# A change to a kernel

A Trainium2 kernel in raw Bass. Each change is traced through the code before it is run; then its result is given, and at the end why.

## The inputs

From the reference program:

~~~python
kernel_name = 'mk_perceiver_d2_seqx_r8_b15bf7'
~~~

The reference program's inputs, by name, type and shape:

~~~text
x: float32 [1, 64, 128]
ctx_1024: float32 [1, 6272, 128]
L0_xattn_Wq: float32 [128, 128]
L0_xattn_bq: float32 [128]
L0_xattn_Wk: float32 [128, 128]
L0_xattn_bk: float32 [128]
L0_xattn_Wv: float32 [128, 128]
L0_xattn_bv: float32 [128]
L0_xattn_Wo: float32 [128, 128]
L0_xattn_bo: float32 [128]
L0_attn_Wq: float32 [16, 64, 128]
L0_attn_bq: float32 [16, 64]
L0_attn_Wk: float32 [16, 64, 128]
L0_attn_bk: float32 [16, 64]
L0_attn_Wv: float32 [16, 64, 128]
L0_attn_bv: float32 [16, 64]
L0_attn_proj: float32 [1024, 128]
L0_ffn_router_w: float32 [128, 8]
L0_ffn_w1: float32 [8, 128, 128]
L0_ffn_w2: float32 [8, 128, 128]
L0_ffn_shared_gate_up: float32 [128, 256]
L0_ffn_shared_down: float32 [128, 128]
L0_ffn_shared_gate_w: float32 [128, 1]
L1_xattn_Wq: float32 [128, 128]
L1_xattn_bq: float32 [128]
L1_xattn_Wk: float32 [128, 128]
L1_xattn_bk: float32 [128]
L1_xattn_Wv: float32 [128, 128]
L1_xattn_bv: float32 [128]
L1_xattn_Wp: float32 [128, 128]
L1_xattn_bp: float32 [128]
L1_xattn_q_gamma: float32 [8]
L1_xattn_q_beta: float32 [8]
L1_xattn_k_gamma: float32 [8]
L1_xattn_k_beta: float32 [8]
L1_attn_qkv_w: float32 [384, 128]
L1_attn_qkv_b: float32 [384]
L1_attn_proj_w: float32 [128, 128]
L1_attn_proj_b: float32 [128]
L1_ffn_gate_w: float32 [128, 32]
L1_ffn_shared_gate_w: float32 [128, 256]
L1_ffn_shared_up_w: float32 [128, 256]
L1_ffn_shared_down_w: float32 [256, 128]
L1_ffn_routed_gate_w: float32 [32, 128, 256]
L1_ffn_routed_up_w: float32 [32, 128, 256]
L1_ffn_routed_down_w: float32 [32, 256, 128]
~~~

## The kernel

This version passes the check below. Parts that the changes do not touch are left out, as marked.

~~~python
from contextlib import ExitStack
import numpy as np
import concourse.bass as bass
from concourse import mybir
F32 = mybir.dt.float32
F32R = mybir.dt.float32r
U32 = mybir.dt.uint32
ALU = mybir.AluOpType
ACT = mybir.ActivationFunctionType
AX = mybir.AxisListType.X
P = 128
T = 64
D = 128
S = 6272
H = 16
DH = D // H
NG = 4
HG = H // NG
GC = HG * DH
GQ = HG * T
NT = S // P
BT = 4
NB = -(-NT // BT)
CW = BT * P
AUG = DH + 1
SH = 16
SD = 64
NP_ = SH // 2
E0, E1 = 8, 32
F0, F1 = 128, 256
EW = 3 * F1
EPS = 1e-5
XSCALE = DH ** -0.5
QROWS = 3 * GC
COPIES = P // GC
KC = [(0, 2), (2, 4), (4, 7), (7, 10), (10, NB)]
CTX_PIECES = [0, 512, 1536, 3072, 4608, S]
KEYS_AHEAD = 6
KEY_COPIES = (0, 1, 0)
SHIFT_ROWS = (3, 7)
HALF = P // 2
STEPS_OF_GROUP = [[0]] + [[b, b + 1] for b in range(1, NB, 2)]
PROBS = 3
MAX_BANKS = (4, 5, 7)
ACC = 6
def pair_bank(k):
    return 4 + 2 * (k % 2)
def slot_list():
    out = [("shift", 0, 0)]
    for g in range(1, NG):
        out.append(("max", g, 0))
        if g > 1:
            out.append(("shift", g - 1, 0))
        out += [("max", g, k) for k in range(1, NB)]
    return out + [("shift", NG - 1, 0)]
SLOTS = slot_list()
EARLY_SLOTS = 2
def slots_of_steps():
    out, at = [], EARLY_SLOTS
    for n in range(NG * len(STEPS_OF_GROUP)):
        front, back = (0, 2) if n == 0 else (1, 1)
        out.append(([s for s in range(at, at + front) if s < len(SLOTS)],
                    [s for s in range(at + front, at + front + back) if s < len(SLOTS)]))
        at += front + back
    return out
STEP_SLOTS = slots_of_steps()
def uses(slots):
    return sum(2 if slot[0] == "max" else 1 for slot in slots)
MADE_OF_LAYER = NB + len(SLOTS)
READS_OF_LAYER = NB + uses(SLOTS)
def bank(s, p=0):
    return MAX_BANKS[(uses(SLOTS[:s]) + p) % 3]
def made(l, s):
    return l * MADE_OF_LAYER + NB + s
def reads_before(l, s):
    return l * READS_OF_LAYER + NB + uses(SLOTS[:s])
def score_bank(B):
    g, i = B // NB % NG, B % NB
    first = B - i
    return (2 * (first % 2), 2 - 2 * (first % 2), 4)[i % 3] if g + 1 == NG else 2 * (B % 2)
def score_user(B):
    return max((b for b in range(B - B % (NG * NB), B) if score_bank(b) == score_bank(B)), default=None)
STEPS = 2 * (NB + 1)
DONE = {"out": 4, "ln1": 6, "qk": 10, "v": 14, "probs": 16, "z": 16, "ln2": 18, "ffn": 24, "h": STEPS, "ln3": STEPS}
ACT_DONE = {"ln1": 4, "v": 10, "exp": 10, "ln2": 16, "ffn": 18, "ln3": STEPS}
HI_DONE = {"scores": 3, "z": 5, "h": 9, "y": 11}
def v_schedule(c):
    done = [0, 0, 1, 1, 2, 2] + [2 + min(6, -(-2 * n // 3)) + max(0, 3 * (n - 8) // 4) for n in range(NB)] + [NB - LAST_V]
    at = c + KEYS_AHEAD
    return range(done[at - 1] if at else 0, done[at] if c + 1 < NB else NB - LAST_V)
LAST_V = 2
def v_bank(l, c):
    if l == 0 or c >= NB - LAST_V:
        return 2 + c % 2
    return c if c < 4 else 1 + (c - 1) % 3
def v_user(l, c):
    return max((b for b in range(c) if v_bank(l, b) == v_bank(l, c)), default=None)
def width(c):
    return min(CW, S - c * CW)
def tiles(i):
    return min(BT, NT - i * BT)
HE_CHUNKS = [(0, 2), (2, 8), (8, 16), (16, 24), (24, E1)]
FIRST = [("wk0", P, D), ("bk0", P, 1)]
EARLY = [("wv0", P, D), ("wq0x3", P, NG * QROWS), ("bq0x3", QROWS, NG), ("wo0", P, D)]
LATE = [("wqa", P, SH * SD), ("wka", P, SH * SD), ("wva", P, SH * SD), ("proja", P, NP_ * D),
        ("bqa", P, NP_), ("bka", P, NP_), ("bva", P, SH),
        ("w1", P, (E0 + 2) * F0), ("w2", P, E0 * D), ("sdown0", P, D), ("router0", P, E0 + 1)]
CONST = [("ident", P, P), ("avg", P, P), ("sel", P, 2 * AUG), ("fold", P, T), ("hmask", QROWS, HG),
         ("headmask", P, H), ("causal", P, T), ("iota", P, E1), ("cos", T, DH), ("sin", T, DH),
         ("qgb", QROWS, 2), ("kgb", P, 2), ("x", T, D)]
ROWS = [("bv0", T, D), ("bo0", T, D), ("bv1", T, D), ("bp1", T, D), ("bproj1", T, D), ("bqkv1", T, 3 * D)]
# ... lines 112 to 114 left out
PACKS = {"first": FIRST, "early": EARLY, "late": LATE, "const": CONST, "rows": ROWS, "small1": SMALL1, "raw1": RAW1, "tail1": TAIL1}
def words(pack):
    return sum(w for _, _, w in PACKS[pack])
NEAR = (3 * S - words("tail1")) // EW
assert (E1 - NEAR) * EW <= words("first") + words("early") + words("late")
def perceiver(nc, ctxT, packs, experts, out):
    with ExitStack() as ctx:
        def sb(name, shape, dt=F32):
            return ctx.enter_context(nc.sbuf_tensor(name, shape, dt))
        def sem(name):
            return ctx.enter_context(nc.semaphore(name))
        ps = ctx.enter_context(nc.psum_tensor("ps", [P, 8, 512], F32))
# ... lines 127 to 129 left out
        qst = sb("qst", [P, NG, GQ], F32R)
# ... lines 131 to 134 left out
        rows = sb("rows", [T, words("rows")])
        small1 = sb("small1", [P, words("small1")])
        wk1c = sb("wk1c", [P, D])
        wq1c = sb("wq1c", [P, D])
        qgb1 = sb("qgb1", [P, 2])
        spread = sb("spread", [P, P])
        qsel = sb("qsel", [P, COPIES + 1])
        bk1c = sb("bk1c", [P, 1])
        bk1g = sb("bk1g", [P, 1])
        bq1c = sb("bq1c", [P, 1])
# ... lines 145 to 159 left out
        view = {}
# ... lines 161 to 169 left out
        ident = view["ident"]
        yT = yT2[:, 0:T]
        x = view["x"]
        flat = prob.rearrange("p a b -> p (a b)")
        scratch = flat[:, 2048:3072]
        q_a, q_b, q_d, q_n = (scratch[:, k * GQ:(k + 1) * GQ] for k in range(4))
# ... lines 176 to 178 left out
        s1_km = sa_q[:, 0:GQ]
        s1_v = sa_k[0:T, 0:H * AUG].rearrange("p (h a) -> p h a", a=AUG)
        SL = (E0 + 2) // 2
        f0_sig, f0_h, f0_hT = (flat[:, k * SL * F0:(k + 1) * SL * F0] for k in range(3))
        vflat = vaug.rearrange("p t h a -> p (t h a)")
        f1_mask, f1_x, f1_h1 = (vflat[:, k * E1 * T:(k + 1) * E1 * T].rearrange("p (e q) -> p e q", e=E1) for k in range(3))
        f1_he = (f1_x, f1_h1)
        f1_u, f1_sig, f1_h = (flat[0:T, k * 2 * F1:(k + 1) * 2 * F1].rearrange("p (w f) -> p w f", w=2) for k in range(3))
        f1_hT, y2, f1_row = flat[:, 1536:1792], flat[:, 1792:1920], flat[:, 1920:1984]
        def expert(e):
            return arena[:, e * EW:(e + 1) * EW] if e < NEAR else w0[:, (e - NEAR) * EW:(e - NEAR + 1) * EW]
        in_pack = {n: sem("in_" + n) for n in PACKS}
        in_ctx = [sem(f"in_ctx{i}") for i in range(len(CTX_PIECES) - 1)]
# ... lines 192 to 204 left out
        q_ready = sem("q_ready")
# ... lines 206 to 219 left out
        ln_y = sem("ln_y")
        ln_ps = sem("ln_ps")
        ln_yT = sem("ln_yT")
        once = {}
        def nth(tag):
            return int(tag[2:]) + 1
        def ev(name):
            if name not in once:
                once[name] = sem(name)
            return once[name]
        block = ctx.enter_context(nc.Block())
        @block.sync
        def _(sp):
            def load(pack):
                t, at = base[pack]
                rmax = max(r for _, r, _ in PACKS[pack])
                sp.dma_start(t[0:rmax, at:at + words(pack)], packs[pack][0:rmax, :]).then_inc(in_pack[pack], 16)
            def stack(l, g, k):
                G = NG * l + g
                b0, b1 = KC[k]
                a, b = b0 * CW, min(b1 * CW, S)
                sp.wait_ge(k_split, l * NB + min(b1, NB))
                if G >= 2:
                    sp.wait_ge(scores_done, NB * (G - 2) + b1)
                else:
                    sp.wait_ge(ones_set, G + 1)
                for c, low in enumerate(KEY_COPIES):
                    sp.dma_start(kst[c:P:COPIES, G % 2, a:b].bitcast(F32),
                                 (klo if low else khi)[g * GC:(g + 1) * GC, a:b]).then_inc(in_stack[G % 2][k], 16)
            def load_experts(i, e0, e1):
                t, at = (arena, e0 * EW) if e0 < NEAR else (w0, (e0 - NEAR) * EW)
                sp.dma_start(t[:, at:at + (e1 - e0) * EW], experts[:, e0 * EW:e1 * EW]).then_inc(in_exp[i], 16)
            def ctx_piece(i):
                a, b = CTX_PIECES[i], CTX_PIECES[i + 1]
                sp.dma_start(ctx_sb[:, a:b], ctxT[:, a:b]).then_inc(in_ctx[i], 16)
# ... lines 255 to 293 left out
        def _(pool):
            cols = kst[:, 0, :].bitcast(F32)
            nc.gpsimd.memset(cols[:, 0:2 * S // 3], 1.0)
            pool.wait_ge(ln_y, 1)
            nc.gpsimd.memset(cols[:, 2 * S // 3:S], 1.0).then_inc(ones_set, 1)
            pool.wait_ge(ones_set, 1)
            nc.gpsimd.memset(vaug[:, :, :, DH], 1.0).then_inc(v_ones, 1)
            pool.wait_ge(v_ones, 1)
            pool.wait_ge(q_ready, 1)
            nc.gpsimd.memset(kst[:, 1, :].bitcast(F32), 1.0).then_inc(ones_set, 1)
            pool.wait_ge(ones_set, 2)
            pool.wait_ge(av_done, NG * NB)
            nc.gpsimd.memset(flat[:, 0:1024], 0.0).then_inc(ev("qbd_zero"), 1)
            pool.wait_ge(ev("qbd_zero"), 1)
            for p in range(2):
                nc.gpsimd.memset(qst[p * HALF:p * HALF + GC, :, p * P + T:(p + 1) * P].bitcast(F32),
                                 0.0).then_inc(ev("shift_zero"), 1)
                pool.wait_ge(ev("shift_zero"), p + 1)
            for c in range(NB):
                a, b = c * CW, c * CW + width(c)
                pool.wait_ge(k_rstd, c + 1)
                nc.gpsimd.tensor_tensor(klo[:, a:b], klo[:, a:b], khi[:, a:b], ALU.mult).then_inc(k_scaled, 1)
        @block.scalar
        def _(act):
            n = [0]
            def link(ins):
                n[0] += 1
                ins.then_inc(act_step, 1)
                act.wait_ge(act_step, n[0])
            act.dma_start(consts[:, :], packs["const"]).then_inc(in_pack["const"], 16)
            nc.scalar.preload_act_table_set("natural_log_exp_and_others")
            def v_out(l, c):
                k = tiles(c)
                act.wait_ge(v_proj, l * NB + c + 1)
                nc.scalar.activation(vaug[:, BT * c:BT * c + k, :, 0:DH],
                                     ps[:, v_bank(l, c), 0:k * D].rearrange("p (t h d) -> p t h d", t=k, h=H),
                                     ACT.Copy).then_inc(v_set, 1)
            def keys0(c):
                a, b = c * CW, c * CW + width(c)
                act.wait_ge(k_proj, c + 1)
                nc.scalar.activation(khi[:, a:b].bitcast(F32R), ps[:, c % 2, 0:width(c)], ACT.Identity,
                                     bias=view["bk0"]).then_inc(k_full, 1)
            key_step = [0]
            def keys_until(n):
                for step in range(key_step[0], n):
                    c = step // 2
                    if step % 2 == 0 and c < NB:
                        a, b = c * CW, c * CW + width(c)
                        act.wait_ge(k_proj, NB + c + 1)
                        nc.scalar.activation(klo[:, a:b], ps[:, c % 2, 0:width(c)], ACT.Identity, bias=bk1g[:, 0:1],
                                             scale=view["kgb"][:, 0:1])
                        nc.scalar.activation(khi[:, a:b], ps[:, c % 2, 0:width(c)], ACT.Square,
                                             bias=bk1c[:, 0:1]).then_inc(k_sq, 1)
                    if step % 2 and c >= 1:
                        v = (c - 1) % 2
                        a, b = (c - 1) * CW, (c - 1) * CW + width(c - 1)
                        act.wait_ge(k_var, c)
                        link(nc.scalar.activation(khi[:, a:b], ps[:, 2 + v, 0:b - a], ACT.Ln, bias=eps_col[:, 0:1]))
                        nc.scalar.activation(khi[:, a:b], khi[:, a:b], ACT.Exp, scale=-0.5).then_inc(k_rstd, 1)
                    key_step[0] = step + 1
            def exps(l):
                for g in range(NG):
                    for i in range(NB):
                        G = NG * l + g
                        B = G * NB + i
                        if B >= PROBS:
                            act.wait_ge(av_done, B - PROBS + 1)
                        act.wait_ge(scores_done, B + 1)
                        b0, w = score_bank(B), tiles(i) * P
                        nc.scalar.activation(prob[:, B % PROBS, :].rearrange("p (u c) -> p u c", u=2)[:, :, 0:w],
                                             ps[:, b0:b0 + 2, 0:w], ACT.Exp, scale=XSCALE).then_inc(exp_done, 1)
                        if g == 0 and i == 0:
                            for v in range(NB - LAST_V, NB):
                                v_out(l, v)
            def norm_std(tag):
                act.wait_ge(ln_var, nth(tag))
                link(nc.scalar.activation(lnv[:, 0:1], mv[:, 1:2], ACT.Ln, bias=eps_col[0:T, 0:1]))
                nc.scalar.activation(rstd[:, 0:1], lnv[:, 0:1], ACT.Exp, scale=-0.5).then_inc(ln_std, 1)
            act.wait_ge(ev("eps_set"), 1)
            norm_std("ln0")
            act.wait_ge(in_pack["first"], 16)
            for c in range(-KEYS_AHEAD, NB):
                if c + KEYS_AHEAD < NB:
                    keys0(c + KEYS_AHEAD)
                for v in v_schedule(c):
                    v_out(0, v)
            exps(0)
            act.wait_ge(ev("l1_weights"), 1)
            for s in range(2):
                for k in range(len(KC)):
                    act.wait_ge(in_stack[s][k], 48 * 2)
            keys_until(ACT_DONE["ln1"])
            norm_std("ln1")
            keys_until(ACT_DONE["v"])
            act.wait_ge(ev("sa0_shifted"), 1)
            nc.scalar.activation(sa_s[:], sa_s[:], ACT.Exp, scale=SD ** -0.5).then_inc(ev("sa0_exp"), 1)
            keys_until(ACT_DONE["exp"])
            act.wait_ge(ev("sa0_v"), 1)
            nc.scalar.activation(sa_v[0:T, :], ps[0:T, 4:6, :].rearrange("p a b -> p (a b)"),
                                 ACT.Copy).then_inc(ev("sa0_vs"), 1)
            keys_until(ACT_DONE["ln2"])
            norm_std("ln2")
            keys_until(ACT_DONE["ffn"])
            nc.scalar.preload_act_table_set("exp_and_others")
            act.wait_ge(ev("ffn0_negmax"), 1)
            nc.scalar.activation(stat[:, 0:E0], ps[:, 6, 0:E0], ACT.Exp, bias=stat[:, 8:9], accum_out=stat[:, 9:10])
            nc.scalar.activation(stat[:, 10:11], ps[:, 6, E0:E0 + 1], ACT.Tanh, scale=0.5).then_inc(ev("ffn0_exp"), 1)
            act.wait_ge(ev("ffn0_hidden"), 1)
            nc.scalar.activation(f0_sig[:], ps[:, 4:6, :].rearrange("p a b -> p (a b)")[:, 0:SL * F0],
                                 ACT.Tanh, scale=0.5).then_inc(ev("ffn0_sig"), 1)
# ... lines 404 to 407 left out
            v_out(1, 0)
            act.wait_ge(ev("q1_ps"), 1)
            nc.scalar.activation(q_n[:, 0:T], ps[:, 6, 0:T], ACT.Square, bias=bq1c[:, 0:1]).then_inc(ev("q1_sq"), 1)
            act.wait_ge(ev("q1_var"), 1)
            link(nc.scalar.activation(q_n[:, T:2 * T], ps[:, 6, T:2 * T], ACT.Ln, bias=eps_col[:, 0:1]))
            nc.scalar.activation(q_n[:, T:2 * T], q_n[:, T:2 * T], ACT.Exp, scale=-0.5).then_inc(ev("q1_std"), 1)
            for c in range(1, NB - LAST_V):
                v_out(1, c)
            exps(1)
            norm_std("ln4")
            for u in range(2):
                half = sa_s[:, u * 4 * T:(u + 1) * 4 * T]
                act.wait_ge(ev("sa1_shifted"), u + 1)
                nc.scalar.activation(half, half, ACT.Exp, scale=DH ** -0.5).then_inc(ev("sa1_exp"), 1)
            act.wait_ge(ev("sa1_pT"), 2)
            nc.scalar.activation(sa_pT[0:T, 512:1024], ps[0:T, 4, :], ACT.Copy).then_inc(ev("sa1_pTs1"), 1)
            norm_std("ln5")
            nc.scalar.preload_act_table_set("exp_and_others")
            act.wait_ge(ev("top1"), 1)
            nc.scalar.activation(stat[0:T, 8:9], stat[0:T, 0:1], ACT.Tanh, scale=0.5).then_inc(ev("top1_tanh"), 1)
            act.wait_ge(ev("ffn1_shared"), 1)
            nc.scalar.activation(f1_sig[:, 1, :], ps[0:T, 5, 0:F1], ACT.Tanh, scale=0.5).then_inc(ev("shared_tanh"), 1)
            act.wait_ge(ev("top1_score"), 1)
            act.wait_ge(ev("ffn1_gu"), 1)
            nc.scalar.activation(f1_sig[:, 0, :], ps[0:T, 4, 0:F1], ACT.Tanh, scale=stat[0:T, 11:12]).then_inc(ev("ffn1_sig"), 1)
        @block.vector
        def _(dve):
            n = [0]
            def link(ins):
                n[0] += 1
                ins.then_inc(dve_step, 1)
                dve.wait_ge(dve_step, n[0])
            V = nc.vector
            def norm(tag, copies=1):
                link(V.bn_stats(st6[:, :], x))
                V.bn_aggr(mv[:, :], st6[:, :]).then_inc(ln_var, 1)
                dve.wait_ge(ln_var, nth(tag))
                dve.wait_ge(ln_std, nth(tag))
                V.tensor_scalar(y[:, :], x, mv[:, 0:1], rstd[:, 0:1], ALU.subtract, ALU.mult).then_inc(ln_y, 1)
                dve.wait_ge(ln_ps, nth(tag))
                V.tensor_copy(yT2[:, 0:copies * T].rearrange("p (c t) -> p c t", t=T),
                              ps[:, 7, 0:T].unsqueeze(1).to_broadcast([P, copies, T])).then_inc(ln_yT, 1)
            def stack_queries(rows):
                V.tensor_copy(q_b.bitcast(F32R), rows)
                link(V.tensor_scalar(q_a, rows, qsel[:, 2:3], None, ALU.mult))
                for h in range(HG):
                    r = slice(h * GC, (h + 1) * GC)
                    last = V.scalar_tensor_tensor(qst[r, :, h * T:(h + 1) * T], q_b[r, :].rearrange("p (g q) -> p g q", g=NG),
                                                  qsel[r, COPIES:COPIES + 1], q_a[r, :].rearrange("p (g q) -> p g q", g=NG),
                                                  ALU.mult, ALU.add)
                last.then_inc(q_ready, 1)
            def max_pair(l, k):
                dve.wait_ge(max_made, l * MADE_OF_LAYER + k + 1)
                V.tensor_reduce(mx[:, :, k], ps[:, pair_bank(k):pair_bank(k) + 2, 0:width(k)], AX, ALU.max).then_inc(max_read, 1)
            def max_slot(l, s):
                kind, g, k = SLOTS[s]
                dve.wait_ge(max_made, made(l, s) + 1)
                if kind == "max":
                    for p in range(2):
                        V.reduce_max(mx[:, p, k:k + 1], ps[:, bank(s, p), 0:width(k)], AX).then_inc(max_read, 1)
                    if k == NB - 1:
                        shift(reads_before(l, s) + 2)
                    return
                for p in range(2):
                    r, c = slice(p * HALF, p * HALF + GC), slice(p * P, (p + 1) * P)
                    V.tensor_tensor(qst[r, g, c], qst[r, g, c].bitcast(F32), ps[r, bank(s), 0:P],
                                    ALU.subtract).then_inc(shift_ready, 1)
                dve.wait_ge(shift_ready, 2 * (NG * l + g + 1))
                dve.sem_inc(max_read, 1)
            def shift(reads):
                dve.wait_ge(max_read, reads)
                link(V.tensor_reduce(mtop[:, :], mx[:, :, :], AX, ALU.max))
                hi, lo = (mhl[:, :, r] for r in SHIFT_ROWS)
                link(V.tensor_copy(hi.bitcast(F32R), mtop[:, :]))
                V.tensor_tensor(lo.bitcast(F32R), mtop[:, :], hi, ALU.subtract).then_inc(shift_cols, 1)
            def copy_acc(G):
                dve.wait_ge(av_done, NB * (G + 1))
                if G >= 1:
                    dve.wait_ge(o_ready, G)
                V.tensor_copy(avsb[:, :], ps[:, ACC, 0:GQ]).then_inc(acc_copied, 1)
            key_step = [0]
            def keys_until(n):
                for c in range(key_step[0], min(n, NB)):
                    a, b = c * CW, c * CW + width(c)
                    dve.wait_ge(k_scaled, c + 1)
                    V.tensor_scalar(khi[:, a:b].bitcast(F32R), klo[:, a:b], view["kgb"][:, 1:2], None,
                                    ALU.add).then_inc(k_full, 1)
                    dve.wait_ge(k_full, NB + c + 1)
                    V.scalar_tensor_tensor(klo[:, a:b], klo[:, a:b], view["kgb"][:, 1:2], khi[:, a:b],
                                           ALU.add, ALU.subtract).then_inc(k_split, 1)
                    key_step[0] = c + 1
            def split(c):
                a, b = c * CW, c * CW + width(c)
                dve.wait_ge(k_full, c + 1)
                V.scalar_tensor_tensor(klo[:, a:b], ps[:, c % 2, 0:width(c)], view["bk0"], khi[:, a:b],
                                       ALU.add, ALU.subtract).then_inc(k_split, 1)
            def cross(l):
                G0 = NG * l
                for k in range(NB):
                    if l == 0 and k + KEYS_AHEAD < NB:
                        split(k + KEYS_AHEAD)
                    max_pair(l, k)
                shift(reads_before(l, 0))
                for s in range(EARLY_SLOTS):
                    max_slot(l, s)
                for n, (front, back) in enumerate(STEP_SLOTS):
                    g, j = divmod(n, len(STEPS_OF_GROUP))
                    for s in front + back:
                        max_slot(l, s)
                    if j == 0 and g >= 1:
                        copy_acc(G0 + g - 1)
                    if l == 1 and g == NG - 1 and j == 1:
                        dve.wait_ge(ev("bias1_T"), 1)
                        V.tensor_copy(attT[:, :], ps[:, 7, 0:T]).then_inc(ev("bias1_Ts"), 1)
                        link(V.tensor_tensor(x, x, view["bp1"], ALU.add))
                        dve.wait_ge(ev("bias1_out"), 1)
                        link(V.tensor_tensor(x, ps[0:T, 7, D:2 * D], x, ALU.add))
                    if l == 0 and g == NG - 1 and j == 1:
                        dve.wait_ge(ev("l1_ps"), 1)
                        V.tensor_copy(wk1c[:, :], ps[:, 7, 0:D])
                        V.tensor_copy(bk1c[:, :], ps[:, 7, D:D + 1])
                        V.tensor_tensor(bk1g[:, :], ps[:, 7, D:D + 1], view["kgb"][:, 0:1], ALU.mult)
                        V.tensor_copy(bq1c[:, :], ps[:, 7, D + 1:D + 2])
                        V.tensor_copy(qgb1[0:QROWS, :], view["qgb"])
                        V.tensor_copy(qgb1[QROWS:P, :], ps[QROWS:P, 7, D + 2:D + 4]).then_inc(ev("l1_wk"), 1)
                        V.tensor_copy(wq1c[:, :], ps[:, 7, D + 4:2 * D + 4]).then_inc(ev("l1_weights"), 1)
                copy_acc(G0 + NG - 1)
            def cross_out(l, tag, bv=None, bo=None):
                dve.wait_ge(o_ready, NG * (l + 1))
                o = ps[0:T, ACC, GQ:GQ + H * AUG].rearrange("p (h a) -> p h a", a=AUG)
                link(V.reciprocal(stat[0:T, 0:H], o[:, :, DH]))
                att = y[:, :].rearrange("p (h a) -> p h a", a=DH)
                att_ins = V.tensor_tensor(att, o[:, :, 0:DH], stat[0:T, 0:H].unsqueeze(2).to_broadcast([T, H, DH]), ALU.mult)
                if bv is not None:
                    link(att_ins)
                    V.tensor_tensor(y[:, :], y[:, :], bv, ALU.add).then_inc(ev(f"{tag}_att"), 1)
                    link(V.tensor_tensor(x, x, bo, ALU.add))
                else:
                    att_ins.then_inc(ev(f"{tag}_att"), 1)
                dve.wait_ge(ev(f"{tag}_attps"), 1)
                V.tensor_copy(attT[:, :], ps[:, 6, 0:T]).then_inc(ev(f"{tag}_attT"), 1)
                dve.wait_ge(ev(f"{tag}_proj"), 1)
                link(V.tensor_tensor(x, ps[0:T, 6, 128:256], x, ALU.add))
            def shifted_scores(tag):
                s3 = sa_s[:].rearrange("p (j k) -> p j k", k=T)
                scores3 = ps[:, 6, :].rearrange("p (j k) -> p j k", k=T)
                dve.wait_ge(ev(f"{tag}_scores"), 1)
                link(V.tensor_reduce(stat[:, 0:8], scores3, AX, ALU.max))
                V.tensor_tensor(s3, scores3, stat[:, 0:8].unsqueeze(2).to_broadcast([P, 8, T]),
                                ALU.subtract).then_inc(ev(f"{tag}_shifted"), 1)
            def turned(tag, half):
                dve.wait_ge(ev(f"{tag}_pT"), half + 1)
                V.tensor_copy(sa_pT[0:T, half * 512:(half + 1) * 512], ps[0:T, 4 + half, :]).then_inc(ev(f"{tag}_pTs"), 1)
            V.memset(eps_col[:, :], EPS).then_inc(ev("eps_set"), 1)
            V.memset(qst[:, :, :].bitcast(F32), 0.0)
            V.memset(mhl[:, :, :], 0.0)
            dve.wait_ge(in_pack["const"], 16)
            V.memset(q_d, 0.0)
            V.tensor_reduce(q_n[:, 0:GC], ident.rearrange("p (g j) -> p j g", g=NG), AX, ALU.max)
            link(V.tensor_reduce(qsel[:, 0:COPIES], ident.rearrange("p (j c) -> p c j", c=COPIES), AX, ALU.max))
            V.tensor_copy(spread.rearrange("p (j c) -> p j c", c=COPIES),
                          q_n[:, 0:GC].unsqueeze(2).to_broadcast([P, GC, COPIES])).then_inc(ev("spread"), 1)
            V.tensor_reduce(mask4[:, :], view["headmask"].rearrange("p (g j) -> p j g", g=NG), AX, ALU.max)
            link(V.tensor_tensor(qsel[:, COPIES:], qsel[:, 0:1], qsel[:, 1:2], ALU.add))
            link(V.tensor_tensor(qsel[:, COPIES:], qsel[:, COPIES:], qsel[:, 2:3], ALU.subtract))
            norm("ln0")
            dve.wait_ge(in_pack["first"], 16)
            split(0)
            dve.wait_ge(in_pack["early"], 16)
            dve.wait_ge(ev("q0_ps"), 1)
            link(V.tensor_copy(q_n[:, T:T + 1], ps[:, 6, GQ + T:GQ + T + 1]))
            for g in range(NG):
                r = slice(g * GC, (g + 1) * GC)
                last = V.tensor_scalar(q_d[r, g * T:(g + 1) * T], ps[r, 6, GQ:GQ + T], q_n[r, T:T + 1], None, ALU.add)
            last.then_inc(ev("q0_n"), 1)
            dve.wait_ge(ev("q0_rows"), 1)
            stack_queries(ps[:, 6, 0:GQ])
            for c in range(1, KEYS_AHEAD):
                split(c)
            cross(0)
            dve.wait_ge(in_pack["rows"], 16)
            cross_out(0, "x0", view["bv0"], view["bo0"])
            norm("ln1")
# ... lines 591 to 597 left out
            V.tensor_tensor(sa_k[:].rearrange("p (j q) -> p j q", q=T), ps[:, 5, :].rearrange("p (j q) -> p j q", q=T),
                            view["bka"].unsqueeze(2).to_broadcast([P, NP_, T]), ALU.add).then_inc(ev("sa0_qk"), 1)
            keys_until(HI_DONE["scores"])
            shifted_scores("sa0")
# ... lines 602 to 649 left out
            V.tensor_copy(f0_hT[:, (SL - 1) * F0:(SL - 1) * F0 + T], ps[:, 6, 64:64 + T])
            V.tensor_copy(f0_hT[:, 0:(SL - 1) * F0], ps[:, 7, :]).then_inc(ev("ffn0_hTs"), 1)
            keys_until(HI_DONE["y"])
            V.memset(q_d, 0.0)
            dve.wait_ge(ev("ffn0_y"), 1)
            link(V.tensor_tensor(x, ps[0:T, 4, 0:D], x, ALU.add))
            norm("ln3")
            keys_until(NB)
            dve.wait_ge(ev("q1_std"), 1)
            link(V.scalar_tensor_tensor(q_n[:, 0:T], ps[:, 6, 0:T], bq1c[:, 0:1], q_n[:, T:2 * T], ALU.add, ALU.mult))
            for g in range(NG):
                r = slice(g * GC, (g + 1) * GC)
                last = V.tensor_scalar(q_d[r, g * T:(g + 1) * T], q_n[r, 0:T], qgb1[r, 0:1], qgb1[r, 1:2], ALU.mult, ALU.add)
            last.then_inc(ev("q1_n"), 1)
            dve.wait_ge(ev("shift_zero"), 2)
            dve.wait_ge(ev("q1_rows"), 1)
            stack_queries(ps[:, 6, GQ:2 * GQ])
            cross(1)
            cross_out(1, "x1")
            norm("ln4")
# ... lines 670 to 677 left out
            link(V.tensor_tensor(r2[:, :, half:DH], qk[:, :, 0:half],
                                 view["sin"][:, half:DH].unsqueeze(1).to_broadcast([T, 2 * H, half]), ALU.mult))
            V.tensor_tensor(s1_r[:, 0:2 * D], s1_r[:, 0:2 * D], s1_r[:, 2 * D:4 * D], ALU.add).then_inc(ev("sa1_rope"), 1)
            link(V.tensor_tensor(x, x, view["bproj1"], ALU.add))
            dve.wait_ge(ev("sa1_qkT"), 1)
            V.tensor_copy(attT[:, :], ps[:, 7, 0:T])
            V.tensor_tensor(s1_km.rearrange("p (j k) -> p j k", k=T), ps[:, 7, T:2 * T].unsqueeze(1).to_broadcast([P, HG, T]),
                            mask4[:, :].unsqueeze(2).to_broadcast([P, HG, T]), ALU.mult).then_inc(ev("sa1_qk"), 1)
            V.memset(s1_v[:, :, DH], 1.0)
            dve.wait_ge(ev("sa1_vps"), 1)
# ... lines 688 to 731 left out
            EC = 8
# ... lines 733 to 754 left out
            dve.wait_ge(ev("ffn1_out"), 1)
            V.tensor_tensor(x, ps[0:T, 4, 0:D], x, ALU.add).then_inc(ev("out_ready"), 1)
        @block.tensor
        def _(pe):
            mm = nc.tensor.matmul
            def one(out_, lhsT, rhs, start=True, stop=True):
                return mm(out_, lhsT, rhs, start=start, stop=stop, skip_group_check=True)
            key_step = [0]
            def keys_until(n):
                for step in range(key_step[0], n):
                    c = step // 2
                    if step % 2 == 0 and c < NB:
                        key_chunk(1, c, wk1c[:, :])
                    if step % 2 and c >= 1:
                        var_chunk(c - 1)
                    key_step[0] = step + 1
            def keep_busy(n, free=0):
                for _ in range(n):
                    one(ps[:, free, 0:2 * P], ident, view["sel"][:, 0:1].to_broadcast([P, 2 * P]))
            def yT_of(tag):
                pe.wait_ge(ln_y, nth(tag))
                nc.tensor.transpose(ps[:, 7, 0:T], y[:, :], ident[0:T, 0:T]).then_inc(ln_ps, 1)
                pe.wait_ge(ln_yT, nth(tag))
            def key_chunk(l, c, w):
                a, b = c * CW, c * CW + width(c)
                if l == 0:
                    for i in range(len(in_ctx)):
                        if CTX_PIECES[i] <= a < CTX_PIECES[i + 1]:
                            pe.wait_ge(in_ctx[i], 16)
                if c >= 2:
                    pe.wait_ge(k_split if l == 0 else k_sq, c - 1)
                one(ps[:, c % 2, 0:width(c)], w, ctx_sb[:, a:b]).then_inc(k_proj, 1)
            def var_chunk(c):
                a, b = c * CW, c * CW + width(c)
                pe.wait_ge(k_sq, c + 1)
                if c >= 2:
                    pe.wait_ge(k_rstd, c - 1)
                one(ps[:, 2 + c % 2, 0:width(c)], view["avg"], khi[:, a:b]).then_inc(k_var, 1)
            def v_chunk(l, c, w):
                if v_user(l, c) is not None:
                    pe.wait_ge(v_set, l * NB + v_user(l, c) + 1)
                for t in range(tiles(c)):
                    a = (BT * c + t) * P
                    last = one(ps[:, v_bank(l, c), t * D:(t + 1) * D], ctx_sb[:, a:a + P], w)
                last.then_inc(v_proj, 1)
            def stack_there(G, k):
                for j, (b0, b1) in enumerate(KC):
                    if b0 == k:
                        pe.wait_ge(in_stack[G % 2][j], 48 * (G // 2 + 1))
            def half_scores(G, k, banks):
                a, b = k * CW, k * CW + width(k)
                for p in range(2):
                    r = slice(p * HALF, (p + 1) * HALF)
                    last = one(ps[:, banks[p], 0:width(k)], qst[r, G % NG, p * P:(p + 1) * P], kst[r, G % 2, a:b])
                last.then_inc(max_made, 1)
            def max_pair(l, k):
                stack_there(NG * l, k)
                if k >= 2:
                    pe.wait_ge(max_read, l * READS_OF_LAYER + k - 1)
                half_scores(NG * l, k, (pair_bank(k), pair_bank(k) + 1))
            def max_slot(l, s):
                kind, g, k = SLOTS[s]
                G = NG * l + g
# ... lines 818 to 827 left out
            def scores(G, i):
                B = NB * G + i
# ... lines 830 to 846 left out
            def weighted(G, i):
                B = NB * G + i
# ... lines 849 to 860 left out
            def gather(G):
                g = G % NG
                pe.wait_ge(acc_copied, G + 1)
                for h in range(HG):
                    c = GQ + (HG * g + h) * AUG
                    last = one(ps[0:T, ACC, c:c + AUG], avsb[:, h * T:(h + 1) * T],
                               view["sel"][:, (h % 2) * AUG:(h % 2 + 1) * AUG], start=False)
                last.then_inc(o_ready, 1)
            def cross(l, wv):
                G0 = NG * l
                for s in range(EARLY_SLOTS):
                    max_slot(l, s)
                before = []
                for n, (front, back) in enumerate(STEP_SLOTS):
                    g, j = divmod(n, len(STEPS_OF_GROUP))
                    here = [(G0 + g, i) for i in STEPS_OF_GROUP[j]]
                    for s in front:
                        max_slot(l, s)
                    for G, i in here:
                        scores(G, i)
                    if n == 0:
                        for v in range(NB - LAST_V, NB):
                            v_chunk(l, v, wv)
                    for m, s in enumerate(back):
                        max_slot(l, s)
                        if l == 0 and n == 0:
                            if m == 0:
                                pe.wait_ge(v_set, NB - 1)
                            keep_busy(2, 3)
                    for G, i in before:
                        weighted(G, i)
                    if j == 1 and g >= 1:
                        gather(G0 + g - 1)
                    if l == 1 and g == NG - 1 and j == 1:
                        pe.wait_ge(max_read, 2 * READS_OF_LAYER)
                        nc.tensor.transpose(ps[:, 7, 0:T], view["bv1"], ident[0:T, 0:T]).then_inc(ev("bias1_T"), 1)
                    if l == 1 and g == NG - 1 and j == 2:
                        pe.wait_ge(ev("bias1_Ts"), 1)
                        one(ps[0:T, 7, D:2 * D], attT[:, :], view["wp1"]).then_inc(ev("bias1_out"), 1)
                    if l == 0 and g == NG - 1 and j == 1:
                        pe.wait_ge(in_pack["raw1"], 16)
                        pe.wait_ge(max_read, READS_OF_LAYER)
                        one(ps[:, 7, 0:D], view["wk1"], view["cen"])
                        one(ps[:, 7, D:D + 1], view["cen"], view["bk1"])
                        for q in range(NG):
                            one(ps[q * GC:(q + 1) * GC, 7, D + 1:D + 2], view["cen"][0:QROWS, 0:GC], view["bq1x3"][:, q:q + 1])
                        one(ps[QROWS:P, 7, D + 2:D + 4], ident[0:QROWS, 0:GC], view["qgb"])
                        one(ps[:, 7, D + 4:2 * D + 4], view["wq1"], view["cen"]).then_inc(ev("l1_ps"), 1)
                    before = here
                for G, i in before:
                    weighted(G, i)
                gather(G0 + NG - 1)
            def cross_out(w, tag):
                pe.wait_ge(ev(f"{tag}_att"), 1)
                nc.tensor.transpose(ps[:, 6, 0:T], y[:, :], ident[0:T, 0:T]).then_inc(ev(f"{tag}_attps"), 1)
                pe.wait_ge(ev(f"{tag}_attT"), 1)
                one(ps[0:T, 6, 128:256], attT[:, :], w).then_inc(ev(f"{tag}_proj"), 1)
            def causal_mask(bnk, heads=4):
                one(ps[:, bnk, 0:heads * T], ident, view["causal"].unsqueeze(1).to_broadcast([P, heads, T]), stop=False)
            def turn_probs(tag, ready, steps=0, busy=0):
                pe.wait_ge(ev(ready), 1)
                for j in range(8):
                    last = nc.tensor.transpose(ps[0:T, 4 + j // 4, (j % 4) * P:(j % 4 + 1) * P], sa_s[:, j * T:(j + 1) * T], ident)
                    if j % 4 == 3:
                        last.then_inc(ev(f"{tag}_pT"), 1)
                keys_until(steps)
                keep_busy(busy)
                pe.wait_ge(ev(f"{tag}_pTs"), 2)
            pe.wait_ge(in_pack["first"], 16)
            key_chunk(0, 0, view["wk0"])
            pe.wait_ge(in_pack["const"], 16)
            yT_of("ln0")
            pe.wait_ge(in_pack["early"], 16)
            for g in range(NG):
                r = slice(g * GC, (g + 1) * GC)
                one(ps[r, 6, GQ:GQ + T], view["wq0x3"][:, g * QROWS:g * QROWS + GC], yT[:, :])
            for g in range(NG):
                r = slice(g * GC, (g + 1) * GC)
                last = one(ps[r, 6, GQ + T:GQ + T + 1], ident[0:QROWS, 0:GC], view["bq0x3"][:, g:g + 1])
            last.then_inc(ev("q0_ps"), 1)
            for c in range(-KEYS_AHEAD, NB):
                if 0 < c + KEYS_AHEAD < NB:
                    key_chunk(0, c + KEYS_AHEAD, view["wk0"])
                if c == 1 - KEYS_AHEAD:
                    pe.wait_ge(ev("q0_n"), 1)
                    pe.wait_ge(ev("spread"), 1)
                    one(ps[:, 6, 0:GQ], spread[:, :], q_d).then_inc(ev("q0_rows"), 1)
                if c == 0:
                    pe.wait_ge(q_ready, 1)
                if c >= 0:
                    max_pair(0, c)
                for v in v_schedule(c):
# ... lines 953 to 1017 left out
            yT_of("ln3")
            one(ps[:, 6, 0:T], wq1c[:, :], yT[:, :]).then_inc(ev("q1_ps"), 1)
            pe.wait_ge(k_rstd, NB)
            v_chunk(1, 2, view["wv1"])
            pe.wait_ge(ev("q1_sq"), 1)
            one(ps[:, 6, T:2 * T], view["avg"], q_n[:, 0:T]).then_inc(ev("q1_var"), 1)
            v_chunk(1, 3, view["wv1"])
            v_chunk(1, 4, view["wv1"])
            pe.wait_ge(ev("q1_n"), 1)
            one(ps[:, 6, GQ:2 * GQ], spread[:, :], q_d).then_inc(ev("q1_rows"), 1)
            v_chunk(1, 5, view["wv1"])
            v_chunk(1, 6, view["wv1"])
            keep_busy(2)
            pe.wait_ge(q_ready, 2)
            for c in range(NB):
                max_pair(1, c)
                if c in (3, 7, 11, 12):
# ... lines 1035 to 1044 left out
            pe.wait_ge(in_pack["tail1"], 16)
            one(ps[0:T, 4, 0:2 * D], yT[:, :], view["wqkv1"][:, 0:2 * D], start=False).then_inc(ev("sa1_qkps"), 1)
            one(ps[0:T, 5, 0:D], yT[:, :], view["wqkv1"][:, 2 * D:3 * D], start=False).then_inc(ev("sa1_vps"), 1)
            causal_mask(6)
            keep_busy(1)
# ... lines 1050 to 1122 left out
def _constants():
# ... lines 1124 to 1130 left out
    c["cen3"] = np.concatenate([np.tile(cen[:, g * GC:(g + 1) * GC], (1, 3)) for g in range(NG)], axis=1)
# ... lines 1132 to 1138 left out
    c["iota"] = np.tile(np.arange(E1, dtype=np.float32), (P, 1))
# ... lines 1140 to 1146 left out
def _blocks(w, n):
    return w.reshape(n, P, -1).transpose(1, 0, 2).reshape(P, -1)
def _layout(i):
    a = dict(_constants())
    rep = lambda v: np.broadcast_to(v[None, :], (T, v.shape[0]))
    g3 = lambda w: np.concatenate([np.tile(w[:, g * GC:(g + 1) * GC], (1, 3)) for g in range(NG)], axis=1)
    b3 = lambda b: np.tile(b.reshape(NG, GC).T, (3, 1))
# ... lines 1154 to 1160 left out
    a["bva"] = np.tile(i["L0_attn_bv"].T, (2, 1))
# ... lines 1162 to 1173 left out
    gb = np.stack([np.tile(i["L1_xattn_q_gamma"], H), np.tile(i["L1_xattn_q_beta"], H)], axis=1)
    a["qgb"] = gb[:QROWS]
    a["kgb"] = np.stack([np.tile(i["L1_xattn_k_gamma"], H), np.tile(i["L1_xattn_k_beta"], H)], axis=1)
# ... lines 1177 to 1193 left out
def kernel(**inputs):
    import concourse.bacc as _bacc
    from concourse.bass_utils import run_bass_kernel_spmd as _run
    i = {k: np.asarray(v) for k, v in inputs.items()}
    ctxT, packs, experts = _layout(i)
    arrays = {"in_ctxT": ctxT, "in_experts": experts, **{"in_" + n: a for n, a in packs.items()}}
    nc = _bacc.Bacc("TRN2", target_bir_lowering=False, num_devices=1)
    aps = {n: nc.dram_tensor(n, a.shape, mybir.dt.from_np(a.dtype), kind="ExternalInput").ap() for n, a in arrays.items()}
    out = nc.dram_tensor("out", (T, D), F32, kind="ExternalOutput").ap()
    perceiver(nc, aps["in_ctxT"], {n: aps["in_" + n] for n in packs}, aps["in_experts"], out)
    r = _run(nc, [arrays], core_ids=[0])
    return r.results[0]["out"].reshape(1, T, D)
~~~

## The check

Each version is built for the chip and then run in the instruction-level simulator with its race detector on. The run must end, and the outputs must be finite and agree with the reference within bounds. A version can fail by a data race, a semaphore race, a deadlock, NaN or inf, wrong values, a read of memory that it has not written, or a refusal by the build. The simulator fills memory that was never written with NaN and refuses most reads of bytes that still belong to an earlier tile.

## Change 1, to the kernel above

~~~diff
--- before.py
+++ after.py
@@ -36,6 +36,7 @@
 KC = [(0, 2), (2, 4), (4, 7), (7, 10), (10, NB)]
 CTX_PIECES = [0, 512, 1536, 3072, 4608, S]
 KEYS_AHEAD = 6
+WARM = 4
 KEY_COPIES = (0, 1, 0)
 SHIFT_ROWS = (3, 7)
 HALF = P // 2
@@ -137,8 +138,7 @@
         wk1c = sb("wk1c", [P, D])
         wq1c = sb("wq1c", [P, D])
         qgb1 = sb("qgb1", [P, 2])
-        spread = sb("spread", [P, P])
-        qsel = sb("qsel", [P, COPIES + 1])
+        spread = sb("spread", [P, P + COPIES - 1])
         bk1c = sb("bk1c", [P, 1])
         bk1g = sb("bk1g", [P, 1])
         bq1c = sb("bq1c", [P, 1])
@@ -179,12 +179,17 @@
         s1_km = sa_q[:, 0:GQ]
         s1_v = sa_k[0:T, 0:H * AUG].rearrange("p (h a) -> p h a", a=AUG)
         SL = (E0 + 2) // 2
+        QROW = GQ + 2 * T
         f0_sig, f0_h, f0_hT = (flat[:, k * SL * F0:(k + 1) * SL * F0] for k in range(3))
         vflat = vaug.rearrange("p t h a -> p (t h a)")
         f1_mask, f1_x, f1_h1 = (vflat[:, k * E1 * T:(k + 1) * E1 * T].rearrange("p (e q) -> p e q", e=E1) for k in range(3))
         f1_he = (f1_x, f1_h1)
         f1_u, f1_sig, f1_h = (flat[0:T, k * 2 * F1:(k + 1) * 2 * F1].rearrange("p (w f) -> p w f", w=2) for k in range(3))
         f1_hT, y2, f1_row = flat[:, 1536:1792], flat[:, 1792:1920], flat[:, 1920:1984]
+        q_h, q_l = q_d[:, 0:T], q_d[:, T:2 * T]
+        def query_block(h):
+            r = slice(h * GC, (h + 1) * GC)
+            return qst[r, :, h * T:(h + 1) * T], ps[r, 4:8, QROW:QROW + T]
         def expert(e):
             return arena[:, e * EW:(e + 1) * EW] if e < NEAR else w0[:, (e - NEAR) * EW:(e - NEAR + 1) * EW]
         in_pack = {n: sem("in_" + n) for n in PACKS}
@@ -299,7 +304,7 @@
             pool.wait_ge(ones_set, 1)
             nc.gpsimd.memset(vaug[:, :, :, DH], 1.0).then_inc(v_ones, 1)
             pool.wait_ge(v_ones, 1)
-            pool.wait_ge(q_ready, 1)
+            pool.wait_ge(q_ready, 2)
             nc.gpsimd.memset(kst[:, 1, :].bitcast(F32), 1.0).then_inc(ones_set, 1)
             pool.wait_ge(ones_set, 2)
             pool.wait_ge(av_done, NG * NB)
@@ -365,6 +370,11 @@
                         if g == 0 and i == 0:
                             for v in range(NB - LAST_V, NB):
                                 v_out(l, v)
+            def stack_queries(l):
+                act.wait_ge(ev(f"q{l}_rows"), 1)
+                for h in range(HG // 2, HG):
+                    last = nc.scalar.activation(*query_block(h), ACT.Copy)
+                last.then_inc(q_ready, 1)
             def norm_std(tag):
                 act.wait_ge(ln_var, nth(tag))
                 link(nc.scalar.activation(lnv[:, 0:1], mv[:, 1:2], ACT.Ln, bias=eps_col[0:T, 0:1]))
@@ -375,6 +385,8 @@
             for c in range(-KEYS_AHEAD, NB):
                 if c + KEYS_AHEAD < NB:
                     keys0(c + KEYS_AHEAD)
+                if c == 1 - KEYS_AHEAD:
+                    stack_queries(0)
                 for v in v_schedule(c):
                     v_out(0, v)
             exps(0)
@@ -411,7 +423,10 @@
             act.wait_ge(ev("q1_var"), 1)
             link(nc.scalar.activation(q_n[:, T:2 * T], ps[:, 6, T:2 * T], ACT.Ln, bias=eps_col[:, 0:1]))
             nc.scalar.activation(q_n[:, T:2 * T], q_n[:, T:2 * T], ACT.Exp, scale=-0.5).then_inc(ev("q1_std"), 1)
-            for c in range(1, NB - LAST_V):
+            for c in range(1, 4):
+                v_out(1, c)
+            stack_queries(1)
+            for c in range(4, NB - LAST_V):
                 v_out(1, c)
             exps(1)
             norm_std("ln4")
@@ -447,14 +462,9 @@
                 dve.wait_ge(ln_ps, nth(tag))
                 V.tensor_copy(yT2[:, 0:copies * T].rearrange("p (c t) -> p c t", t=T),
                               ps[:, 7, 0:T].unsqueeze(1).to_broadcast([P, copies, T])).then_inc(ln_yT, 1)
-            def stack_queries(rows):
-                V.tensor_copy(q_b.bitcast(F32R), rows)
-                link(V.tensor_scalar(q_a, rows, qsel[:, 2:3], None, ALU.mult))
-                for h in range(HG):
-                    r = slice(h * GC, (h + 1) * GC)
-                    last = V.scalar_tensor_tensor(qst[r, :, h * T:(h + 1) * T], q_b[r, :].rearrange("p (g q) -> p g q", g=NG),
-                                                  qsel[r, COPIES:COPIES + 1], q_a[r, :].rearrange("p (g q) -> p g q", g=NG),
-                                                  ALU.mult, ALU.add)
+            def stack_queries():
+                for h in range(HG // 2):
+                    last = V.tensor_copy(*query_block(h))
                 last.then_inc(q_ready, 1)
             def max_pair(l, k):
                 dve.wait_ge(max_made, l * MADE_OF_LAYER + k + 1)
@@ -558,30 +568,24 @@
             def turned(tag, half):
                 dve.wait_ge(ev(f"{tag}_pT"), half + 1)
                 V.tensor_copy(sa_pT[0:T, half * 512:(half + 1) * 512], ps[0:T, 4 + half, :]).then_inc(ev(f"{tag}_pTs"), 1)
+            V.memset(flat[:, 0:P], 0.0).then_inc(ev("zeros"), 1)
             V.memset(eps_col[:, :], EPS).then_inc(ev("eps_set"), 1)
             V.memset(qst[:, :, :].bitcast(F32), 0.0)
             V.memset(mhl[:, :, :], 0.0)
+            link(V.memset(spread[:, :], 0.0))
             dve.wait_ge(in_pack["const"], 16)
-            V.memset(q_d, 0.0)
-            V.tensor_reduce(q_n[:, 0:GC], ident.rearrange("p (g j) -> p j g", g=NG), AX, ALU.max)
-            link(V.tensor_reduce(qsel[:, 0:COPIES], ident.rearrange("p (j c) -> p c j", c=COPIES), AX, ALU.max))
-            V.tensor_copy(spread.rearrange("p (j c) -> p j c", c=COPIES),
-                          q_n[:, 0:GC].unsqueeze(2).to_broadcast([P, GC, COPIES])).then_inc(ev("spread"), 1)
+            V.tensor_reduce(spread[:, COPIES - 1::COPIES], ident.rearrange("p (g j) -> p j g", g=NG), AX,
+                            ALU.max).then_inc(ev("spread"), 1)
             V.tensor_reduce(mask4[:, :], view["headmask"].rearrange("p (g j) -> p j g", g=NG), AX, ALU.max)
-            link(V.tensor_tensor(qsel[:, COPIES:], qsel[:, 0:1], qsel[:, 1:2], ALU.add))
-            link(V.tensor_tensor(qsel[:, COPIES:], qsel[:, COPIES:], qsel[:, 2:3], ALU.subtract))
             norm("ln0")
             dve.wait_ge(in_pack["first"], 16)
             split(0)
             dve.wait_ge(in_pack["early"], 16)
             dve.wait_ge(ev("q0_ps"), 1)
-            link(V.tensor_copy(q_n[:, T:T + 1], ps[:, 6, GQ + T:GQ + T + 1]))
-            for g in range(NG):
-                r = slice(g * GC, (g + 1) * GC)
-                last = V.tensor_scalar(q_d[r, g * T:(g + 1) * T], ps[r, 6, GQ:GQ + T], q_n[r, T:T + 1], None, ALU.add)
-            last.then_inc(ev("q0_n"), 1)
+            link(V.tensor_copy(q_h.bitcast(F32R), ps[:, 6, GQ:GQ + T]))
+            V.tensor_tensor(q_l, ps[:, 6, GQ:GQ + T], q_h, ALU.subtract).then_inc(ev("q0_n"), 1)
             dve.wait_ge(ev("q0_rows"), 1)
-            stack_queries(ps[:, 6, 0:GQ])
+            stack_queries()
             for c in range(1, KEYS_AHEAD):
                 split(c)
             cross(0)
@@ -650,20 +654,18 @@
             V.tensor_copy(f0_hT[:, (SL - 1) * F0:(SL - 1) * F0 + T], ps[:, 6, 64:64 + T])
             V.tensor_copy(f0_hT[:, 0:(SL - 1) * F0], ps[:, 7, :]).then_inc(ev("ffn0_hTs"), 1)
             keys_until(HI_DONE["y"])
-            V.memset(q_d, 0.0)
             dve.wait_ge(ev("ffn0_y"), 1)
             link(V.tensor_tensor(x, ps[0:T, 4, 0:D], x, ALU.add))
             norm("ln3")
             keys_until(NB)
             dve.wait_ge(ev("q1_std"), 1)
             link(V.scalar_tensor_tensor(q_n[:, 0:T], ps[:, 6, 0:T], bq1c[:, 0:1], q_n[:, T:2 * T], ALU.add, ALU.mult))
-            for g in range(NG):
-                r = slice(g * GC, (g + 1) * GC)
-                last = V.tensor_scalar(q_d[r, g * T:(g + 1) * T], q_n[r, 0:T], qgb1[r, 0:1], qgb1[r, 1:2], ALU.mult, ALU.add)
-            last.then_inc(ev("q1_n"), 1)
+            V.tensor_scalar(q_h.bitcast(F32R), q_n[:, 0:T], qgb1[:, 0:1], qgb1[:, 1:2], ALU.mult, ALU.add)
+            link(V.tensor_scalar(q_n[:, 2 * T:3 * T], q_n[:, 0:T], qgb1[:, 0:1], qgb1[:, 1:2], ALU.mult, ALU.add))
+            V.tensor_tensor(q_l, q_n[:, 2 * T:3 * T], q_h, ALU.subtract).then_inc(ev("q1_n"), 1)
             dve.wait_ge(ev("shift_zero"), 2)
             dve.wait_ge(ev("q1_rows"), 1)
-            stack_queries(ps[:, 6, GQ:2 * GQ])
+            stack_queries()
             cross(1)
             cross_out(1, "x1")
             norm("ln4")
@@ -775,6 +777,14 @@
                 pe.wait_ge(ln_y, nth(tag))
                 nc.tensor.transpose(ps[:, 7, 0:T], y[:, :], ident[0:T, 0:T]).then_inc(ln_ps, 1)
                 pe.wait_ge(ln_yT, nth(tag))
+            def query_rows(l):
+                pe.wait_ge(ev(f"q{l}_n"), 1)
+                for c, part in enumerate((q_h, q_h, q_l)):
+                    for g in range(NG):
+                        r = slice(g * GC, (g + 1) * GC)
+                        last = one(ps[:, 4 + g, QROW:QROW + T], spread[r, COPIES - 1 - c:COPIES - 1 - c + P], part[r, :],
+                                   start=(c == 0), stop=(c == 2))
+                last.then_inc(ev(f"q{l}_rows"), 1)
             def key_chunk(l, c, w):
                 a, b = c * CW, c * CW + width(c)
                 if l == 0:
@@ -926,27 +936,31 @@
                 keys_until(steps)
                 keep_busy(busy)
                 pe.wait_ge(ev(f"{tag}_pTs"), 2)
+            pe.wait_ge(ev("zeros"), 1)
+            for _ in range(WARM):
+                one(ps[:, 3, 0:2 * P], flat[:, 0:P], flat[:, 0:1].to_broadcast([P, 2 * P]))
             pe.wait_ge(in_pack["first"], 16)
             key_chunk(0, 0, view["wk0"])
             pe.wait_ge(in_pack["const"], 16)
-            yT_of("ln0")
+            pe.wait_ge(ln_y, nth("ln0"))
+            nc.tensor.transpose(ps[:, 7, 0:T], y[:, :], ident[0:T, 0:T]).then_inc(ln_ps, 1)
             pe.wait_ge(in_pack["early"], 16)
             for g in range(NG):
                 r = slice(g * GC, (g + 1) * GC)
-                one(ps[r, 6, GQ:GQ + T], view["wq0x3"][:, g * QROWS:g * QROWS + GC], yT[:, :])
+                one(ps[r, 6, GQ:GQ + T], ident[0:QROWS, 0:GC], view["bq0x3"][:, g:g + 1].to_broadcast([QROWS, T]), stop=False)
+            pe.wait_ge(ln_yT, nth("ln0"))
             for g in range(NG):
                 r = slice(g * GC, (g + 1) * GC)
-                last = one(ps[r, 6, GQ + T:GQ + T + 1], ident[0:QROWS, 0:GC], view["bq0x3"][:, g:g + 1])
+                last = one(ps[r, 6, GQ:GQ + T], view["wq0x3"][:, g * QROWS:g * QROWS + GC], yT[:, :], start=False)
             last.then_inc(ev("q0_ps"), 1)
             for c in range(-KEYS_AHEAD, NB):
                 if 0 < c + KEYS_AHEAD < NB:
                     key_chunk(0, c + KEYS_AHEAD, view["wk0"])
                 if c == 1 - KEYS_AHEAD:
-                    pe.wait_ge(ev("q0_n"), 1)
                     pe.wait_ge(ev("spread"), 1)
-                    one(ps[:, 6, 0:GQ], spread[:, :], q_d).then_inc(ev("q0_rows"), 1)
+                    query_rows(0)
                 if c == 0:
-                    pe.wait_ge(q_ready, 1)
+                    pe.wait_ge(q_ready, 2)
                 if c >= 0:
                     max_pair(0, c)
                 for v in v_schedule(c):
@@ -1023,12 +1037,11 @@
             one(ps[:, 6, T:2 * T], view["avg"], q_n[:, 0:T]).then_inc(ev("q1_var"), 1)
             v_chunk(1, 3, view["wv1"])
             v_chunk(1, 4, view["wv1"])
-            pe.wait_ge(ev("q1_n"), 1)
-            one(ps[:, 6, GQ:2 * GQ], spread[:, :], q_d).then_inc(ev("q1_rows"), 1)
+            query_rows(1)
             v_chunk(1, 5, view["wv1"])
             v_chunk(1, 6, view["wv1"])
             keep_busy(2)
-            pe.wait_ge(q_ready, 2)
+            pe.wait_ge(q_ready, 4)
             for c in range(NB):
                 max_pair(1, c)
                 if c in (3, 7, 11, 12):
~~~

### Trace

**Step 1. Hunks in order.**
1. `WARM = 4`: a constant.
2. `spread` grows to [128, 131]; `qsel` goes.
3. `QROW = 256 + 128 = 384`; `q_h`, `q_l` are halves of `q_d[:, 0:128]`; `query_block(h)` pairs a `qst` block with `ps[r, 4:8, 384:448]`.
4. Pool waits `q_ready` at 2.
5. ACT gains `stack_queries(l)` for h = 2, 3, called at c = -5 in layer 0 and after `v_out(1, 3)` in layer 1.
6. DVE `stack_queries()` copies h = 0, 1.
7. DVE prologue: `zeros`, the `spread` memset, a strided reduce; the `q_d` memset and `qsel` go; `q0_n` now follows the `q_h`/`q_l` split.
8. DVE layer 1: same split; `q_d` memset removed.
9. PE: `query_rows(l)`, 12 matmuls into banks 4 to 7; warm matmuls into bank 3; the bias accumulates in bank 6; `q_ready` waits become 2 and 4.

**Step 2. Spread arithmetic.** `spread[:, COPIES - 1::COPIES]` is columns 3, 7, ..., 127, which is 32 columns and matches GC. Row p gets a 1 at column 3 + 4(p mod 32). The stationary slice for part c starts at 3-c, so its one sits at m = 4j + c. The slices are 3:131, 2:130 and 1:129, all inside 131. Row 4j receives `q_h`, 4j+1 `q_h`, 4j+2 `q_l`, 4j+3 zero. The old selector gave rounded, rounded, remainder, zero, paired with `KEY_COPIES = (0, 1, 0)`. The meaning is unchanged.

**Step 3. Block mapping.** Bank 4+g holds group g, and `query_block` sends its dimension of 4 banks to `qst[r, g, h*64:...]`. Output partition m = 4j + c lies in quadrant j // 8, which is head h. For h = 3, partitions 96 to 127 and columns 192:256 receive j = 24 to 31. This equals the old placement.

**Step 4. Do the matmuls in `query_rows` collide or lose sums?** Each g uses K = 32 at row tile 32g and writes only bank 4+g, so different row tiles never share a bank within this loop. `start=(c == 0)` clears bank 4+g once; c = 1 and 2 then add there. No other matmul starts on these banks between them. The Trainium skill's PSUM page says such a start clears the `has_written` bits of the whole bank on the quadrants written, so pending sums in banks 4 to 7 must be considered.

Layer 0: bank 6 columns 256:320 are read by both DVE instructions before `q0_n`, and bank 7 was copied before `ln_yT`. Layer 1: bank 6 columns 0:128 are consumed by ACT before `q1_std` and by the linked DVE instruction before `q1_n`; bank 4's `ffn0_y` result is linked before `norm("ln3")`. V chunks use banks 0 to 3. Nothing pending is cleared in the printed lines.

**Step 5. Columns 384:400 of bank 6 overlap the later gather region 256:400, which uses `start=False`. Do stale bits matter?** The old code also left bits, those of the old row product in 0:256. The opening clear sits in `weighted`, which is left out, so the new columns cannot be followed to that line. However, `half_scores` uses `pair_bank` 6 with full-width starts on all quadrants over bank 6 before any gather, already writing columns 384:400 in both versions. The query rows add no new state there.

**Step 6. ACT and DVE read banks 4 to 7 together.** DVE takes partitions 0 to 63 and ACT 64 to 127. The PSUM page states that different quadrants of one bank may be accessed at once. PE's next writer is `max_pair`, behind `q_ready` 2 or 4. Each layer gives one DVE and one ACT increment, so neither threshold can be met by one engine alone, and layer 1's increments lie behind `q1_rows`. Both engines are FIFO, so `last` carries the earlier copy.

**Step 7. `qst` writers.** ACT now writes without waiting for `shift_zero`. Pool's p = 1 memset covers partitions 64 to 95, columns 192:256 of each g; ACT writes 64 to 95 at 128:192 and 96 to 127 at 192:256. The bytes are disjoint. Layer 0's zeroing precedes `q0_n`, hence `q0_rows`. Old PE reads and DVE shifts precede `q1_rows`. DVE's later shift of ACT's h = 2 block follows `max_made`, which follows `q_ready`. PE reads after Pool's zeros because DVE's increment waits `shift_zero` 2.

**Step 8. Removed memsets.** `q_h` and `q_l` are written on all 128 partitions, and nothing else of `q_d` is read. In layer 1, `q_n[:, 128:192]` is written and linked before use; the preceding `q_h` write is earlier in the same FIFO, one instruction back and covered by the later completion. `qgb1` has rows 0:96 and 96:128 written in layer 0's cross. `q_l` is unrounded there but the copy to `qst` rounds it, as the old last operation did. Both tensor_scalars compute the same value, one rounded, so the remainder is right.

**Step 9. Deadlock, layer 0.** PE at c = -5 issues `key_chunk(0, 1)` with no split wait, then waits `q0_n`. DVE needs `k_full` 1 (ACT's `keys0(0)`, at c = -6) and `q0_ps`. ACT does `keys0(1)`, then waits `q0_rows`. At c = -4, key chunk 2 needs `k_split` 1, already given. The chain moves.

**Step 10. Deadlock, layer 1.** `v_chunk(1, 4)` uses bank 1 and needs `v_out(1, 1)`, which ACT performs before `stack_queries(1)`. Chunks 5 and 6 use banks 2 and 3 and need `v_out` 2 and 3, also earlier. `query_rows(1)` needs `q1_n`, which follows `q1_std`. `v_out(1, 4)` comes after, with chunk 4 already issued. Pool reaches `shift_zero` from `av_done` 52, independent of layer 1. No cycle appears.

**Step 11. Bias and warm-up.** The bias matmul has K = 96, M = 32, N = 64, with a zero-step moving operand like the one in `keep_busy`. It starts quadrant g; the weight matmul adds with `start=False` after `ln_yT`. Other quadrants' starts do not clear it. `early` and `const` are both waited first. Warm matmuls read `flat[:, 0:128]` behind `zeros`; the first later overwrite by ACT's exp waits `scores_done`, from the same PE queue. Bank 3 is next started by a V chunk on PE.

**Step 12. Operands and space.** Copies from fp32 PSUM into F32R SBUF, starting at partitions 0, 32, 64 and 96, meet the printed access rules. SBUF shrinks by 4 bytes per partition; one semaphore is added, and its total is not computable here. No printed use of `qsel` remains.

**Step 13. Weighing.** No fault was found. The riskiest access is ACT's layer 1 write to `qst` beside Pool's zeroing. It is closed by the disjoint `query_block` slice and by DVE's `dve.wait_ge(ev("shift_zero"), 2)` before PE's `q_ready` 4. The forecast is a pass, with leftover doubt on unseen lines.

Verdict before the run: it passes the check (chance of passing: 86 in 100).

### Result

The version passed the check. It also gave the right result on a Trainium2 chip.

## Why change 1 passed

A near version failed with a data race:

~~~text
RaceCondition: Single-core race (core 0)
WRITE(spread) without proper synchronization with prior op READ(spread) which is PE instruction #4, but this WRITE is only synchronized with PE instructions through #0.
Prior Instruction I-1662 :  PE Matmult out=[dt.float32@ps_set+1536:[[4096, 128], [1, 256]]] in=[dt.float32@spread_set:[[131, 128], [0, 256]], dt.float32@spread_set:[[131, 128], [1, 128]]] start_tensor_calc=True stop_tensor_calc=True tile_size=(128, 128) tile_position=(0, 0) 
[cut]
~~~

From that version to this one:

~~~diff
--- before.py
+++ after.py
@@ -569,9 +569,9 @@
                 dve.wait_ge(ev(f"{tag}_pT"), half + 1)
                 V.tensor_copy(sa_pT[0:T, half * 512:(half + 1) * 512], ps[0:T, 4 + half, :]).then_inc(ev(f"{tag}_pTs"), 1)
-            V.memset(spread[:, :], 0.0).then_inc(ev("spread_zero"), 1)
+            V.memset(flat[:, 0:P], 0.0).then_inc(ev("zeros"), 1)
             V.memset(eps_col[:, :], EPS).then_inc(ev("eps_set"), 1)
             V.memset(qst[:, :, :].bitcast(F32), 0.0)
             V.memset(mhl[:, :, :], 0.0)
-            dve.wait_ge(ev("spread_zero"), 1)
+            link(V.memset(spread[:, :], 0.0))
             dve.wait_ge(in_pack["const"], 16)
             V.tensor_reduce(spread[:, COPIES - 1::COPIES], ident.rearrange("p (g j) -> p j g", g=NG), AX,
@@ -937,7 +937,7 @@
                 keep_busy(busy)
                 pe.wait_ge(ev(f"{tag}_pTs"), 2)
-            pe.wait_ge(ev("spread_zero"), 1)
+            pe.wait_ge(ev("zeros"), 1)
             for _ in range(WARM):
-                one(ps[:, 3, 0:2 * P], spread[:, 0:P], spread[:, 0:1].to_broadcast([P, 2 * P]))
+                one(ps[:, 3, 0:2 * P], flat[:, 0:P], flat[:, 0:1].to_broadcast([P, 2 * P]))
             pe.wait_ge(in_pack["first"], 16)
             key_chunk(0, 0, view["wk0"])
~~~

The weakest place is the operand of the `WARM` matmuls. They need zeros early, and the near version took them from `spread`. Its PE waited for `spread_zero`, then read `spread[:, 0:P]` and `spread[:, 0:1]`. DVE waited for its own memset and the `const` load, then wrote `spread[:, COPIES - 1::COPIES]`. No wait on PE stands between.

The message fits: the prior READ is a PE Matmult with row step 131 and output at `ps_set+1536`, which is 3 × 512, bank 3. The cut text does not name the writing instruction; it is likely the strided `tensor_reduce`.

Here the reads go to `flat[:, 0:P]`, behind `pe.wait_ge(ev("zeros"), 1)`, so PE does not touch `spread` before the `spread` semaphore. `link(V.memset(spread[:, :], 0.0))` completes before the reduce on DVE. The `scratch` part of `flat` starts at 2048, clear of 0:128; the next printed writer of those columns is ACT's exp, behind `scores_done`. That increment is in left-out `scores`, on the PE queue, whose matmuls complete in program order by a skill page.

The deciding rule, from the message: a write needs synchronization with an earlier engine's read of the same bytes.

The trace in hindsight. Step 11 decided it: warm matmuls read `flat` "behind `zeros`", with the later exp behind `scores_done`. That last increment lies in left-out `scores`. Step 13 put the main risk elsewhere, at ACT's `qst` write.

Step 12 is false: "SBUF shrinks by 4 bytes per partition". `spread` gains 3 columns, 12 bytes; `qsel` loses 5 columns, 20 bytes; the net is 8 bytes less.

Step 5 is false for layer 1: "the old row product in 0:256". That holds for layer 0; layer 1 wrote `GQ:2 * GQ`, 256:512. The step also rested on left-out `weighted`.

The pass settles, for this version, the stale-bits doubt of step 5, the semaphore count and the deadlock chains; the chip result was right as well.

To carry over. When warm-up matmuls borrow a buffer for their zeros, check that no other engine writes that buffer without first waiting on those matmuls; a semaphore for the zeroing orders the read after the memset, not the next write after the read.
